# A change to a kernel

A Trainium2 kernel in raw Bass. Each change is traced through the code before it is run; then its result is given, and at the end why.

## The inputs

From the reference program:

~~~python
kernel_name = 'mk_cond_seq_d1_seqx_r4_0b3fc7'
_drawn_inputs = setup_inputs
def setup_inputs(seed: int=0):
    np.random.seed(seed)
    _w = jnp.asarray
    def _rec_inputs():
        import jax
        import jax.numpy as jnp
        _rk = jax.random.key(seed)
        x = -0.0003929 + 0.9999 * jax.random.normal(jax.random.fold_in(_rk, 1), (128, 64, 256), jnp.float32)
        _lenS = 64 - jax.random.randint(jax.random.fold_in(_rk, 7), (128,), 0, max(1, 64 // 4) + 1, jnp.int32)
        _lenS2 = 64 - jax.random.randint(jax.random.fold_in(_rk, 8), (128,), 0, max(1, 64 // 4) + 1, jnp.int32)
        cond_256 = -0.0209273 + 1.04763 * jax.random.normal(jax.random.fold_in(_rk, 11), (128, 64), jnp.float32)
        return (x, cond_256)
    x, cond_256 = _rec_inputs()
    def _L0_cond_setup():
        import jax, jax.numpy as jnp
        import numpy as np
        EPS = 1e-06
        def act_quant(x):
            scale = 127.0 / jnp.clip(jnp.max(jnp.abs(x), axis=-1, keepdims=True), 1e-05, None)
            return jnp.clip(jnp.round(x * scale), -128.0, 127.0) / scale
        def weight_quant(w):
            scale = 1.0 / jnp.clip(jnp.mean(jnp.abs(w)), 1e-05, None)
            return jnp.clip(jnp.round(w * scale), -1.0, 1.0) / scale
        key = jax.random.key(seed)
        k0, k1, k2, k3, k4 = jax.random.split(key, 5)
        B, S, D, FF, C = (4, 1024, 256, 1024, 64)
        return {'x': jax.random.normal(k0, (B, S, D), jnp.float32), 'cond': jax.random.normal(k1, (B, C), jnp.float32), 'norm_w': jax.random.normal(k2, (D, C), jnp.float32) * 0.02, 'up_w': jax.random.normal(k3, (2 * FF, D), jnp.float32) * 0.02, 'down_w': jax.random.normal(k4, (D, FF), jnp.float32) * 0.02}
    _L0_cond_all = _L0_cond_setup()
    _L0_cond_in = {k: v for k, v in _L0_cond_all.items() if k in ('norm_w', 'up_w', 'down_w')}
    del _L0_cond_all
    return {'x': x, 'cond_256': cond_256, 'L0_cond_norm_w': _L0_cond_in['norm_w'], 'L0_cond_up_w': _L0_cond_in['up_w'], 'L0_cond_down_w': _L0_cond_in['down_w']}
def setup_inputs(seed=0):
    import zlib
    import numpy as np
    out = dict(_drawn_inputs(seed))
    spreads = {}
    factors = {'cond_256': 8.0, 'L0_cond_norm_w': 8.0}
    for name, (base, spread) in spreads.items():
        noise = np.random.default_rng([zlib.crc32(name.encode()), seed]).standard_normal(out[name].shape)
        drawn = base * np.exp(spread * noise) if base else spread * noise
        out[name] = jnp.asarray(drawn.astype(out[name].dtype))
    for name, factor in factors.items():
        out[name] = (out[name] * factor).astype(out[name].dtype)
    return out
~~~

## The kernel

This version passes the check below. Parts that the changes do not touch are left out, as marked.

~~~python
import concourse.bass as bass
from concourse import mybir
from contextlib import ExitStack
UNROLL = 4
class Tile:
    def __init__(self, place, turn=0):
        self.place, self.turn = place, turn
        self.t = UNROLL * turn + place
        self.par = place % 2
        self.slot = place % UNROLL
        self.loads = turn + place // UNROLL + 1
    def before(self, n):
        return Tile(self.place - n, self.turn)
    def after(self, n):
        return Tile(self.place + n, self.turn)
    def has_before(self, n):
        return not isinstance(self.turn, int) or self.t >= n
def cond_bitlinear_ffn(nc: bass.Bass, x, condT, norm_wT, up_w, down_wT, out):
    fp32, fp16, bf16 = mybir.dt.float32, mybir.dt.float16, mybir.dt.bfloat16
    int16, int32 = mybir.dt.int16, mybir.dt.int32
    ALU, ACT, AX = mybir.AluOpType, mybir.ActivationFunctionType, mybir.AxisListType
    P = 128
    B, S, D = x.shape
    C = condT.shape[0]
    FF = up_w.shape[0] // 2
    KD = D // P
    NF = FF // P
    TOK = 512
    NG = TOK // P
    NT = B * S // TOK
    BT = TOK // S
    SP_B = P // BT
    VAL, GATE = 0, 1
    HALF = NG // 2
    PAIRS = NF // 2
    PARTS = [(0, 2), (2, 4), (4, 6), (6, 8)]
    EPS = 1e-6
    QMIN = 1e-5
    TINY = 1e-30
    W_TOP, H_TOP = 2.0 ** 14, 2.0 ** 10
    EXP_BITS = 0x7F800000
# ... lines 42 to 44 left out
    with ctx:
        def sb(name, shape, dt):
            return ctx.enter_context(nc.sbuf_tensor(name, shape, dt))
        def pb(name, shape, dt=fp32):
            return ctx.enter_context(nc.psum_tensor(name, shape, dt))
        def sem(name):
            return ctx.enter_context(nc.semaphore(name))
        ident = sb("ident", [P, P], fp32)
# ... lines 53 to 55 left out
        cond_sb = sb("cond_sb", [C, B], fp32)
        norm_sb = sb("norm_sb", [C, D], fp32)
        scaleT = sb("scaleT", [P, KD, B], fp32)
# ... lines 59 to 62 left out
        w_nat = sb("w_nat", [P, NF, 2, D], fp32)
        wmax = sb("wmax", [P, NF, 2], fp32)
        wpow = sb("wpow", [P, NF, 2], fp32)
        wrec = sb("wrec", [P, NF, 2], fp32)
# ... lines 67 to 76 left out
        drec = sb("drec", [P, 1], fp32)
        dmean127 = sb("dmean127", [P, 1], fp32)
        x_sb = sb("x_sb", [P, UNROLL, NG * D], fp32)
        squares_out = sb("squares_out", [P, NG, D], fp32)
        msq = sb("msq", [P, NG], fp32)
        msq_eps = sb("msq_eps", [P, NG], fp32)
        rms = sb("rms", [P, NG], fp32)
        xr = sb("xr", [P, NG, D], fp32)
        hT = sb("hT", [P, KD, TOK], fp32)
        h_hi = sb("h_hi", [P, 2, KD, TOK], fp16)
        h_lo = sb("h_lo", [P, 2, KD, TOK], fp16)
# ... lines 88 to 94 left out
        qscale = sb("qscale", [P, NG], fp32)
# ... lines 96 to 99 left out
        y_out = sb("y_out", [P, 2, NG * D], fp32)
        ps_gate = [pb(f"ps_gate{i}", [P, TOK]) for i in range(2)]
        ps_val = [pb(f"ps_val{i}", [P, TOK]) for i in range(2)]
        ps_xT = pb("ps_xT", [P, TOK])
        ps_mT = pb("ps_mT", [P, TOK])
        ps_sc = pb("ps_sc", [P, TOK])
        ps_y = pb("ps_y", [P, HALF * D])
        cond_loaded = sem("cond_loaded")
        w_loaded = [sem(f"w_loaded{c}") for c in range(NF)]
        dw_loaded = sem("dw_loaded")
        x_loaded = [sem(f"x_loaded{i}") for i in range(UNROLL)]
        y_stored = [sem(f"y_stored{i}") for i in range(2)]
        const_ready = sem("const_ready")
        rms_step = sem("rms_step")
        rms_ready = sem("rms_ready")
        hi_ready = sem("hi_ready")
        lo_ready = sem("lo_ready")
        y_summed = sem("y_summed")
        setup_step = sem("setup_step")
        wrec_ready = sem("wrec_ready")
        wsplit_ready = sem("wsplit_ready")
# ... lines 121 to 123 left out
        dsum_ready = sem("dsum_ready")
        dw_ready = sem("dw_ready")
        hT_ready = sem("hT_ready")
        h_ready = sem("h_ready")
        amax_ready = sem("amax_ready")
        part_ready = sem("part_ready")
        tmax_ready = sem("tmax_ready")
# ... lines 131 to 137 left out
        wscaled_ready = sem("wscaled_ready")
        whi_ready = sem("whi_ready")
        msq_ready = sem("msq_ready")
        xr_ready = sem("xr_ready")
        gelu_ready = sem("gelu_ready")
        q_ready = sem("q_ready")
        y_scaled = sem("y_scaled")
        wT_ready = sem("wT_ready")
        scale_ready = sem("scale_ready")
        smaxT_ready = sem("smaxT_ready")
        spowB_ready = sem("spowB_ready")
        dtotal_ready = sem("dtotal_ready")
        xT_ready = sem("xT_ready")
        gate_ready = sem("gate_ready")
        val_ready = sem("val_ready")
        amaxT_ready = sem("amaxT_ready")
        qscaleB_ready = sem("qscaleB_ready")
        y_ready = sem("y_ready")
        y_last_ready = sem("y_last_ready")
        W_BANKS = [ps_mT, ps_sc, ps_y]
        X0_BANKS = [ps_xT, ps_gate[1]]
        LAST_BANKS = ps_gate + ps_val
        W_AHEAD = 2
        W_GROUPS = [(0, 1), (1, 2), (2, 4), (4, 6), (6, 8)]
        GROUPS_FIRST = 3
        def group_of(c):
            return [g for g, (lo, hi) in enumerate(W_GROUPS) if lo <= c < hi][0]
        TURNS = (NT - 4) // UNROLL
# ... lines 166 to 168 left out
        def _(sp):
            sp.dma_start(cond_sb[:, :], condT).then_inc(cond_loaded, 16)
            sp.dma_start(norm_sb[:, :], norm_wT).then_inc(cond_loaded, 16)
            sp.dma_start(x_sb[:, 0, :], x_tiles[0, :, :]).then_inc(x_loaded[0], 16)
            w_chunks = up_w.rearrange("(s c p) d -> c p s d", s=2, p=P)
            for c in range(NF):
                sp.dma_start(w_nat[:, c, :, :], w_chunks[c, :, :, :]).then_inc(w_loaded[c], 16)
            sp.dma_start(x_sb[:, 1, :], x_tiles[1, :, :]).then_inc(x_loaded[1], 16)
            sp.dma_start(dw[:, :, :], down_wT.rearrange("(f p) d -> p f d", p=P)).then_inc(dw_loaded, 16)
            for t in range(2, UNROLL):
                sp.dma_start(x_sb[:, t, :], x_tiles[t, :, :]).then_inc(x_loaded[t], 16)
            def store_and_load(tile, load=True):
                sp.wait_ge(y_summed, 2 * tile.t + 2)
                sp.dma_start(out_tiles[bass.ds(tile.t, 1), :, :].rearrange("t p m -> p t m"),
                             y_out[:, tile.par:tile.par + 1, :]).then_inc(y_stored[tile.par], 16)
                if load:
                    sp.dma_start(x_sb[:, tile.slot:tile.slot + 1, :],
                                 x_tiles[bass.ds(tile.t + UNROLL, 1), :, :].rearrange("t p m -> p t m"))\
                        .then_inc(x_loaded[tile.slot], 16)
            with sp.Fori(0, NT // UNROLL - 1) as turn:
                for place in range(UNROLL):
                    store_and_load(Tile(place, turn))
            for t in range(NT - UNROLL, NT - 1):
                store_and_load(Tile(t), load=False)
            last = Tile(NT - 1)
            for half in range(2):
                cols = slice(half * HALF * D, (half + 1) * HALF * D)
                sp.wait_ge(y_last_summed, (half + 1) * HALF)
                sp.dma_start(out_tiles[last.t, :, cols], y_out[:, last.par, cols]).then_inc(y_stored[last.par], 16)
            sp.wait_ge(y_stored[0], 16 * (NT // 2))
            sp.wait_ge(y_stored[1], 16 * (NT // 2 + 1))
        @block.gpsimd
        def _(pool):
            nc.gpsimd.memset(ones[:, :], 1.0).then_inc(const_ready, 1)
            nc.gpsimd.memset(half_neg[:, :], -0.5).then_inc(const_ready, 1)
            nc.gpsimd.memset(eps[:, :], EPS).then_inc(const_ready, 1)
            nc.gpsimd.memset(ident[:, :], 0.0).then_inc(const_ready, 1)
            pool.wait_ge(const_ready, 4)
            nc.gpsimd.affine_select(out=ident[:, :], in_=ident[:, :], compare_op=ALU.not_equal, fill=1.0,
                                    base=0, pattern=[[-1, P]], channel_multiplier=1).then_inc(const_ready, 1)
            def rms_prep(tile):
                pool.wait_ge(msq_ready, tile.t + 1)
                nc.gpsimd.tensor_tensor(msq_eps[:, :], msq[:, :], eps[:, :], ALU.add).then_inc(rms_step, 1)
                pool.wait_ge(rms_step, tile.t + 1)
                nc.gpsimd.tensor_tensor(rms[:, :], msq_eps[:, :], half_neg[:, :], ALU.pow).then_inc(rms_ready, 1)
            def w_scale(c):
                pool.wait_ge(wrec_ready, group_of(c) + 1)
                nc.gpsimd.tensor_tensor(w_nat[:, c, :, :], w_nat[:, c, :, :],
                                        wrec[:, c, :].unsqueeze(2).broadcast_to([P, 2, D]), ALU.mult)\
                    .then_inc(wscaled_ready, 1)
            def low_part(tile, k):
                if k == 0 and tile.has_before(2):
                    pool.wait_ge(val_ready, NF * (tile.t - 1))
                pool.wait_ge(hi_ready, KD * tile.t + k + 1)
                nc.gpsimd.tensor_tensor(h_lo[:, tile.par, k, :], hT[:, k, :], h_hi[:, tile.par, k, :],
                                        ALU.subtract).then_inc(lo_ready, 1)
            def sum_y(tile, half):
                if half == 0 and tile.has_before(2):
                    pool.wait_ge(y_stored[tile.par], 8 * (tile.t - tile.par))
                pool.wait_ge(y_scaled, 2 * tile.t + half + 1)
                cols = slice(half * HALF * D, (half + 1) * HALF * D)
                nc.gpsimd.tensor_tensor(y_out[:, tile.par, cols], y_sc[:, half, :], x_sb[:, tile.slot, cols],
                                        ALU.add).then_inc(y_summed, 1)
            def step(tile, post=True, prep=True, old=True):
                if prep:
                    rms_prep(tile.after(1))
                if old:
                    sum_y(tile.before(2), 1)
                if prep:
                    for k in range(KD):
                        low_part(tile.after(1), k)
                if post:
                    sum_y(tile.before(1), 0)
            rms_prep(Tile(0))
            w_scale(0)
            w_scale(1)
            for k in range(KD):
                low_part(Tile(0), k)
            w_scale(2)
            w_scale(3)
            rms_prep(Tile(1))
            for c in range(4, NF):
                w_scale(c)
            for k in range(KD):
                low_part(Tile(1), k)
            step(Tile(1), old=False)
            with pool.Fori(0, TURNS) as turn:
                for j in range(UNROLL):
                    step(Tile(2 + j, turn))
            step(Tile(NT - 2))
            step(Tile(NT - 1), prep=False)
            sum_y(Tile(NT - 2), 1)
        @block.scalar
        def _(act):
            def squares(tile):
                if tile.has_before(1):
                    act.wait_ge(rms_ready, tile.t)
                act.wait_ge(x_loaded[tile.slot], 16 * tile.loads)
                for n in range(NG):
                    ins = nc.scalar.activation(squares_out[:, n, :], x_sb[:, tile.slot, n * D:(n + 1) * D], ACT.Square,
                                               scale=D ** -0.5, accum_out=msq[:, n:n + 1])
                ins.then_inc(msq_ready, 1)
            def scale_x(tile):
                if tile.has_before(1):
                    act.wait_ge(xT_ready, KD * tile.t)
                act.wait_ge(rms_ready, tile.t + 1)
                for n in range(NG):
                    ins = nc.scalar.activation(xr[:, n, :], x_sb[:, tile.slot, n * D:(n + 1) * D],
                                               ACT.Copy, scale=rms[:, n:n + 1])
                ins.then_inc(xr_ready, 1)
            def high_part(tile, k):
                if k == 0 and tile.has_before(2):
                    act.wait_ge(val_ready, NF * (tile.t - 1))
                    act.wait_ge(lo_ready, KD * (tile.t - 1))
                act.wait_ge(hT_ready, KD * tile.t + k + 1)
                nc.scalar.copy(h_hi[:, tile.par, k, :], hT[:, k, :]).then_inc(hi_ready, 1)
            def w_high(c):
                act.wait_ge(wT_ready, c + 1)
                nc.scalar.copy(w_hi[:, c, :, :, :].rearrange("p s k f -> p (s k f)"), W_BANKS[c % 3][:, :])\
                    .then_inc(whi_ready, 1)
            def gelu(tile, c):
                n = NF * tile.t + c
                if tile.has_before(1) or c >= 2:
                    act.wait_ge(h_ready, n - 1)
                if not tile.has_before(1):
                    act.wait_ge(comp_ready, group_of(c) + 1)
                act.wait_ge(gate_ready, n + 1)
                nc.scalar.activation(gel[:, c % 2, :], ps_gate[c % 2][:, :], ACT.Gelu,
                                     scale=comp[:, c, GATE:GATE + 1]).then_inc(gelu_ready, 1)
            def cast_q(tile, j):
                if tile.has_before(1):
                    act.wait_ge(y_ready, 2 * tile.t)
                act.wait_ge(qint_ready, PAIRS * tile.t + j + 1)
                nc.scalar.copy(q_bf[:, 2 * j:2 * j + 2, :], q_int[:, 2 * j:2 * j + 2, :]).then_inc(q_ready, 1)
            def scale_y(tile, half):
                if tile.has_before(1):
                    act.wait_ge(y_summed, 2 * tile.t + half - 1)
                act.wait_ge(y_ready, 2 * tile.t + half + 1)
                for g in range(HALF):
                    n = half * HALF + g
                    ins = nc.scalar.activation(y_sc[:, half, g * D:(g + 1) * D], ps_y[:, g * D:(g + 1) * D],
                                               ACT.Copy, scale=deq[:, tile.par, n:n + 1])
                ins.then_inc(y_scaled, 1)
            def step(tile, up=True, post=True, prep=True, old=True, first=False, second=False):
                for c in range(NF):
                    if c == 0 and old:
                        scale_y(tile.before(2), 1)
                    if c == NF - 1 and post:
                        scale_y(tile.before(1), 0)
                    if up:
                        gelu(tile, c)
                    if c == 0 and prep:
                        squares(tile.after(1))
                    if c == 1 and prep:
                        scale_x(tile.after(1))
                    if post:
                        for j in {2: [0], 3: [1, 2], 5: [3]}.get(c, []):
                            cast_q(tile.before(1), j)
                    if first and c + W_AHEAD < NF:
                        w_high(c + W_AHEAD)
                    if first and c == NF - 2:
                        act.wait_ge(dw_loaded, 16)
                        nc.scalar.activation(dw_abs[:, :, :], dw[:, :, :], ACT.Abs, accum_out=dsum[:, :])\
                            .then_inc(dsum_ready, 1)
                    if second and c == 0:
                        act.wait_ge(drec_ready, 1)
                        nc.scalar.activation(dw_int[:, :, :], dw[:, :, :], ACT.Copy, scale=drec[:, 0:1])\
                            .then_inc(dwint_ready, 1)
                    if c in (4, 6) and prep:
                        high_part(tile.after(1), (c - 4) // 2)
            act.wait_ge(const_ready, 2)
            nc.scalar.activation(table[:, :], half_neg[:, 0:1], ACT.Gelu).then_inc(table_ready, 1)
            squares(Tile(0))
            scale_x(Tile(0))
            w_high(0)
            for k in range(KD):
                high_part(Tile(0), k)
# ... lines 346 to 357 left out
        def _(dve):
            count = [0]
            def chain(ins):
                count[0] += 1
                ins.then_inc(setup_step, 1)
                dve.wait_ge(setup_step, count[0])
            def scale_power(dst, src, top):
                chain(nc.vector.tensor_scalar(dst, src, TINY, 1.0 / top, ALU.max, ALU.mult))
                chain(nc.vector.tensor_scalar(dst.bitcast(int32), dst.bitcast(int32), EXP_BITS, None,
                                              ALU.bitwise_and))
            def w_scales(g):
                lo, hi = W_GROUPS[g]
                for c in range(lo, hi):
                    dve.wait_ge(w_loaded[c], 16)
                    ins = nc.vector.tensor_reduce(wmax[:, c, :], w_nat[:, c, :, :], AX.X, ALU.max,
                                                  apply_absolute_value=True)
                chain(ins)
                scale_power(wpow[:, lo:hi, :], wmax[:, lo:hi, :], W_TOP)
                nc.vector.reciprocal(wrec[:, lo:hi, :], wpow[:, lo:hi, :]).then_inc(wrec_ready, 1)
            def compensation(g):
                lo, hi = W_GROUPS[g]
                nc.vector.tensor_scalar(comp[:, lo:hi, :], wpow[:, lo:hi, :], spow[:, 0:1], None, ALU.mult)\
                    .then_inc(comp_ready, 1)
            def w_low(c):
                dve.wait_ge(whi_ready, c + 1)
                nc.vector.tensor_tensor(w_lo[:, c, :, :, :].rearrange("p s k f -> p (s k f)"), W_BANKS[c % 3][:, :],
                                        w_hi[:, c, :, :, :].rearrange("p s k f -> p (s k f)"), ALU.subtract)\
                    .then_inc(wsplit_ready, 1)
            def cond_scale():
                dve.wait_ge(scale_ready, 1)
                chain(nc.vector.tensor_scalar(scaleT[:, :, :], ps_xT[:, 0:KD * B].rearrange("p (k b) -> p k b", k=KD),
                                              1.0, None, ALU.add))
                nc.vector.tensor_reduce(smax[:, :], scaleT[:, :, :], AX.XY, ALU.max,
                                        apply_absolute_value=True).then_inc(smax_ready, 1)
            def cond_power():
                dve.wait_ge(smaxT_ready, 1)
                chain(nc.vector.tensor_reduce(stop[:, 0:1], ps_val[0][0:1, 0:P], AX.X, ALU.max))
                chain(nc.vector.tensor_scalar(stop[:, 1:2], stop[:, 0:1], TINY, 1.0 / H_TOP, ALU.max, ALU.mult))
                nc.vector.tensor_scalar(stop[:, 2:3].bitcast(int32), stop[:, 1:2].bitcast(int32), EXP_BITS, None,
                                        ALU.bitwise_and).then_inc(spow_ready, 1)
            def cond_apply():
                dve.wait_ge(spowB_ready, 1)
                chain(nc.vector.tensor_copy(spow[:, :], ps_val[1][:, 0:1]))
                chain(nc.vector.reciprocal(srec[:, :], spow[:, :]))
                chain(nc.vector.tensor_scalar(scaleT[:, :, :], scaleT[:, :, :], srec[:, 0:1], None, ALU.mult))
            def down_weight_mean():
                dve.wait_ge(dtotal_ready, 1)
                chain(nc.vector.tensor_scalar(dmean[:, :], ps_sc[:, 0:1], 1.0 / (D * FF), QMIN, ALU.mult, ALU.max))
                nc.vector.reciprocal(drec[:, :], dmean[:, :]).then_inc(drec_ready, 1)
                chain(nc.vector.tensor_scalar(dmean127[:, :], dmean[:, :], 1.0 / 127.0, None, ALU.mult))
            def ternary_down_weights():
                dve.wait_ge(dwint_ready, 1)
                nc.vector.tensor_scalar(dw_q[:, :, :], dw_int[:, :, :], 1.0, -1.0, ALU.min, ALU.max)\
                    .then_inc(dw_ready, 1)
            def scale_hT(tile, k):
                if tile.has_before(1):
                    dve.wait_ge(lo_ready, KD * (tile.t - 1) + k + 1)
                dve.wait_ge(xT_ready, KD * tile.t + k + 1)
                bank = X0_BANKS[k] if not tile.has_before(1) else ps_xT
                s = scaleT[:, k, bass.ds(BT * tile.t, BT)]
                s = s.unsqueeze(1).unsqueeze(3).broadcast_to([P, NG, BT, SP_B])
                nc.vector.tensor_tensor(hT[:, k, :].rearrange("p (n b s) -> p n b s", n=NG, b=BT),
                                        bank[:, :].rearrange("p (n b s) -> p n b s", n=NG, b=BT),
                                        s, ALU.mult).then_inc(hT_ready, 1)
            def combine(tile, c):
                n = NF * tile.t + c
                if not tile.has_before(1):
                    dve.wait_ge(comp_ready, group_of(c) + 1)
                dve.wait_ge(gelu_ready, n + 1)
                dve.wait_ge(val_ready, n + 1)
                nc.vector.scalar_tensor_tensor(act_h[:, tile.par, c, :], ps_val[c % 2][:, :], comp[:, c, VAL:VAL + 1],
                                               gel[:, c % 2, :], ALU.mult, ALU.mult).then_inc(h_ready, 1)
            def part_max(tile, i):
                lo, hi = PARTS[i]
                dve.wait_ge(h_ready, NF * tile.t + hi)
                nc.vector.tensor_reduce(amax_part[:, i, :], act_h[:, tile.par, lo:hi, :].rearrange("p c t -> p t c"),
                                        AX.X, ALU.max, apply_absolute_value=True).then_inc(part_ready, 1)
# ... lines 435 to 441 left out
            def token_scales(tile):
                dve.wait_ge(amaxT_ready, tile.t + 1)
                nc.vector.tensor_reduce(tmax[:, :], ps_mT[:, :].rearrange("p (n f) -> p n f", n=NG), AX.X,
                                        ALU.max).then_inc(tmax_ready, 1)
                dve.wait_ge(tmax_ready, tile.t + 1)
                nc.vector.tensor_scalar(tclip[:, :], tmax[:, :], QMIN, None, ALU.max).then_inc(tscale_step, 1)
                dve.wait_ge(tscale_step, 2 * tile.t + 1)
                nc.vector.reciprocal(trec[:, :], tclip[:, :]).then_inc(tscale_step, 1)
                nc.vector.tensor_scalar(deq[:, tile.par, :], tclip[:, :], dmean127[:, 0:1], None, ALU.mult)
                dve.wait_ge(tscale_step, 2 * tile.t + 2)
                nc.vector.tensor_scalar(qscale[:, :], trec[:, :], 127.0, None, ALU.mult).then_inc(qscale_ready, 1)
            def quantise(tile, j):
                if tile.has_before(1):
                    dve.wait_ge(q_ready, PAIRS * (tile.t - 1) + j + 1)
                dve.wait_ge(qscaleB_ready, tile.t + 1)
                nc.vector.tensor_tensor(q_int[:, 2 * j:2 * j + 2, :], act_h[:, tile.par, 2 * j:2 * j + 2, :],
                                        ps_sc[:, :].unsqueeze(1).broadcast_to([P, 2, TOK]), ALU.mult)\
                    .then_inc(qint_ready, 1)
            def step(tile, up=True, post=True, prep=True, first=False, second=False):
                for c in range(NF):
                    if up:
                        combine(tile, c)
                    if first and c + W_AHEAD < NF:
                        w_low(c + W_AHEAD)
                    if first and c + GROUPS_FIRST < len(W_GROUPS):
                        w_scales(c + GROUPS_FIRST)
                        compensation(c + GROUPS_FIRST)
                    if c == 0 and post:
                        token_scales(tile.before(1))
                    if post:
                        for j in {1: [0], 2: [1, 2], 4: [3]}.get(c, []):
                            quantise(tile.before(1), j)
                    if second and c == 4:
                        ternary_down_weights()
                    if c in (3, 5) and prep:
                        scale_hT(tile.after(1), (c - 3) // 2)
                    if c % 2 == 1 and up:
                        part_max(tile, c // 2)
            cond_scale()
            w_scales(0)
            cond_power()
            w_scales(1)
            cond_apply()
            w_low(0)
            for k in range(KD):
                scale_hT(Tile(0), k)
            compensation(0)
            compensation(1)
            w_scales(2)
# ... lines 491 to 502 left out
            for j in range(PAIRS):
                quantise(last, j)
            dve.wait_ge(y_stored[last.par], 8 * (last.t - last.par))
            for n in range(NG):
                dve.wait_ge(y_last_ready, n + 1)
                cols = slice(n * D, (n + 1) * D)
                nc.vector.scalar_tensor_tensor(y_out[:, last.par, cols], LAST_BANKS[n][:, 0:D],
                                               deq[:, last.par, n:n + 1], x_sb[:, last.slot, cols],
                                               ALU.mult, ALU.add).then_inc(y_last_summed, 1)
        @block.tensor
        def _(pe):
            def transpose_x(tile, k):
                if k == 0:
                    pe.wait_ge(xr_ready, tile.t + 1)
                if tile.has_before(1):
                    pe.wait_ge(hT_ready, KD * tile.t + k)
                bank = ps_xT if tile.has_before(1) else X0_BANKS[k]
                for n in range(NG):
                    ins = nc.tensor.transpose(bank[:, n * P:(n + 1) * P], xr[:, n, k * P:(k + 1) * P], ident[:, :])
                ins.then_inc(xT_ready, 1)
            def transpose_w(c):
                pe.wait_ge(wscaled_ready, c + 1)
                if c >= 3:
                    pe.wait_ge(wsplit_ready, c - 2)
                for s in (VAL, GATE):
                    for k in range(KD):
                        col = (s * KD + k) * P
                        ins = nc.tensor.transpose(W_BANKS[c % 3][:, col:col + P], w_nat[:, c, s, k * P:(k + 1) * P],
                                                  ident[:, :])
                ins.then_inc(wT_ready, 1)
            def project(bank, tile, c, s, first):
                for k in range(KD):
                    if first:
# ... lines 536 to 544 left out
            def up_chunk(tile, c):
                n = NF * tile.t + c
                later = tile.has_before(1) or c >= 2
                if later:
                    pe.wait_ge(gelu_ready, n - 1)
                project(ps_gate[c % 2][:, :], tile, c, GATE, c == 0).then_inc(gate_ready, 1)
                if later:
                    pe.wait_ge(h_ready, n - 1)
                project(ps_val[c % 2][:, :], tile, c, VAL, False).then_inc(val_ready, 1)
            def transpose_amax(tile):
                pe.wait_ge(amax_ready, (len(PARTS) - 1) * (tile.t + 1))
                if tile.has_before(1):
                    pe.wait_ge(tmax_ready, tile.t)
                for n in range(NG):
                    ins = nc.tensor.transpose(ps_mT[:, n * P:(n + 1) * P], amax[:, tile.par, n * P:(n + 1) * P],
                                              ident[:, :])
                ins.then_inc(amaxT_ready, 1)
            def spread_qscale(tile):
                pe.wait_ge(qscale_ready, tile.t + 1)
                if tile.has_before(1):
                    pe.wait_ge(qint_ready, PAIRS * tile.t)
                for n in range(NG):
                    ins = nc.tensor.transpose(ps_sc[:, n * P:(n + 1) * P], qscale[:, n:n + 1].broadcast_to([P, P]),
                                              ident[:, :])
                ins.then_inc(qscaleB_ready, 1)
            def down(tile, half):
                if half == 0 and not tile.has_before(1):
                    pe.wait_ge(dw_ready, 1)
                if half == 0:
                    pe.wait_ge(q_ready, PAIRS * (tile.t + 1))
                if half == 1 or tile.has_before(1):
                    pe.wait_ge(y_scaled, 2 * tile.t + half)
                for g in range(HALF):
                    n = half * HALF + g
                    for f in range(NF):
                        ins = nc.tensor.matmul(ps_y[:, g * D:(g + 1) * D], q_bf[:, f, n * P:(n + 1) * P],
                                               dw_q[:, f, :], start=(f == 0), stop=(f == NF - 1))
                ins.then_inc(y_ready, 1)
            def step(tile, up=True, post=True, prep=True, first=False):
                for c in range(NF):
                    if first:
                        pe.wait_ge(wsplit_ready, c + 1)
                    if up:
                        up_chunk(tile, c)
                    if first and c + W_AHEAD < NF:
                        transpose_w(c + W_AHEAD)
                    if c == 0 and post:
                        transpose_amax(tile.before(1))
                    if c == 1 and post:
                        spread_qscale(tile.before(1))
                    if c == 2 and prep:
                        transpose_x(tile.after(1), 0)
                    if c == 4 and prep:
                        transpose_x(tile.after(1), 1)
                    if c >= NF - 2 and post:
                        down(tile.before(1), c - (NF - 2))
            pe.wait_ge(const_ready, 5)
            pe.wait_ge(cond_loaded, 32)
            for k in range(KD):
                ins = nc.tensor.matmul(ps_xT[:, k * B:(k + 1) * B], norm_sb[:, k * P:(k + 1) * P], cond_sb[:, :],
                                       start=True, stop=True)
            ins.then_inc(scale_ready, 1)
            pe.wait_ge(smax_ready, 1)
            nc.tensor.transpose(ps_val[0][0:1, 0:P], smax[:, :], ident[:, :]).then_inc(smaxT_ready, 1)
            pe.wait_ge(spow_ready, 1)
            nc.tensor.matmul(ps_val[1][:, 0:1], ones[0:1, :], stop[:, 2:3], start=True, stop=True)\
                .then_inc(spowB_ready, 1)
            transpose_w(0)
            for k in range(KD):
                transpose_x(Tile(0), k)
            transpose_w(1)
            step(Tile(0), post=False, first=True)
            pe.wait_ge(dsum_ready, 1)
            nc.tensor.matmul(ps_sc[:, 0:1], ones[:, :], dsum[:, :], start=True, stop=True).then_inc(dtotal_ready, 1)
            step(Tile(1))
            with pe.Fori(0, TURNS) as turn:
# ... lines 621 to 626 left out
            spread_qscale(last)
            pe.wait_ge(gelu_ready, NF * NT)
            pe.wait_ge(h_ready, NF * NT)
            for j in range(PAIRS):
                pe.wait_ge(q_ready, PAIRS * last.t + j + 1)
                for n in range(NG):
                    for f in range(2 * j, 2 * j + 2):
                        ins = nc.tensor.matmul(LAST_BANKS[n][:, 0:D], q_bf[:, f, n * P:(n + 1) * P], dw_q[:, f, :],
                                               start=(f == 0), stop=(f == NF - 1))
                    if j == PAIRS - 1:
                        ins.then_inc(y_last_ready, 1)
def kernel(x, cond_256, L0_cond_norm_w, L0_cond_up_w, L0_cond_down_w):
    import numpy as _np
    import concourse.bacc as _bacc
    from concourse import mybir as _mybir
    from concourse.bass_utils import run_bass_kernel_spmd as _run
    nc = _bacc.Bacc("TRN2", target_bir_lowering=False, num_devices=1)
    laid_out = {
        "x": _np.ascontiguousarray(x),
        "condT": _np.ascontiguousarray(_np.asarray(cond_256).T),
        "norm_wT": _np.ascontiguousarray(_np.asarray(L0_cond_norm_w).T),
        "up_w": _np.ascontiguousarray(L0_cond_up_w),
        "down_wT": _np.ascontiguousarray(_np.asarray(L0_cond_down_w).T),
    }
    args = [nc.dram_tensor(name, a.shape, _mybir.dt.from_np(a.dtype), kind="ExternalInput").ap()
            for name, a in laid_out.items()]
    out = nc.dram_tensor("out", laid_out["x"].shape, _mybir.dt.float32, kind="ExternalOutput").ap()
    cond_bitlinear_ffn(nc, *args, out)
    r = _run(nc, [laid_out], core_ids=[0])
    return r.results[0]["out"]
~~~

## The check

Each version is built for the chip and then run in the instruction-level simulator with its race detector on. The run must end, and the outputs must be finite and agree with the reference within bounds. A version can fail by a data race, a semaphore race, a deadlock, NaN or inf, wrong values, a read of memory that it has not written, or a refusal by the build. The simulator fills memory that was never written with NaN and refuses most reads of bytes that still belong to an earlier tile. The race detector takes semaphore waits and drains, with what follows from them, as order. Queue order serves between TensorE's matmuls and transposes, except in the row-tile case below; on another engine it does not order a compute instruction's write after an earlier compute instruction's read, whatever the distance. It also counts as data races, when nothing orders them, two engines on one PSUM bank and 32-partition quadrant, reads included; two matmuls from different row tiles of one tiling mode into one bank and quadrant; and two Pool instructions in which different Q7 cores both read or both write the same 16 partitions, the cores being counted from each operand's start partition. A wait on an engine's compute instruction covers its earlier compute instructions. Most reads of SBUF or PSUM bytes last written under another tensor's name are refused, padding included.

## Change 1, to the kernel above

~~~diff
--- before.py
+++ after.py
@@ -15,7 +15,7 @@
         return Tile(self.place + n, self.turn)
     def has_before(self, n):
         return not isinstance(self.turn, int) or self.t >= n
-def cond_bitlinear_ffn(nc: bass.Bass, x, condT, norm_wT, up_w, down_wT, out):
+def cond_bitlinear_ffn(nc: bass.Bass, x, xT, condT, norm_wT, up_w, down_wT, out):
     fp32, fp16, bf16 = mybir.dt.float32, mybir.dt.float16, mybir.dt.bfloat16
     int16, int32 = mybir.dt.int16, mybir.dt.int32
     ALU, ACT, AX = mybir.AluOpType, mybir.ActivationFunctionType, mybir.AxisListType
@@ -77,11 +77,13 @@
         drec = sb("drec", [P, 1], fp32)
         dmean127 = sb("dmean127", [P, 1], fp32)
         x_sb = sb("x_sb", [P, UNROLL, NG * D], fp32)
+        xT_sb = sb("xT_sb", [P, UNROLL, KD * TOK], fp32)
         squares_out = sb("squares_out", [P, NG, D], fp32)
         msq = sb("msq", [P, NG], fp32)
         msq_eps = sb("msq_eps", [P, NG], fp32)
         rms = sb("rms", [P, NG], fp32)
-        xr = sb("xr", [P, NG, D], fp32)
+        scale_now = sb("scale_now", [P, 2, KD, BT], fp32)
+        xs = sb("xs", [P, KD, TOK], fp32)
         hT = sb("hT", [P, KD, TOK], fp32)
         h_hi = sb("h_hi", [P, 2, KD, TOK], fp16)
         h_lo = sb("h_lo", [P, 2, KD, TOK], fp16)
@@ -100,7 +102,7 @@
         y_out = sb("y_out", [P, 2, NG * D], fp32)
         ps_gate = [pb(f"ps_gate{i}", [P, TOK]) for i in range(2)]
         ps_val = [pb(f"ps_val{i}", [P, TOK]) for i in range(2)]
-        ps_xT = pb("ps_xT", [P, TOK])
+        ps_rms = pb("ps_rms", [P, TOK])
         ps_mT = pb("ps_mT", [P, TOK])
         ps_sc = pb("ps_sc", [P, TOK])
         ps_y = pb("ps_y", [P, HALF * D])
@@ -108,12 +110,13 @@
         w_loaded = [sem(f"w_loaded{c}") for c in range(NF)]
         dw_loaded = sem("dw_loaded")
         x_loaded = [sem(f"x_loaded{i}") for i in range(UNROLL)]
+        xT_loaded = [sem(f"xT_loaded{i}") for i in range(UNROLL)]
         y_stored = [sem(f"y_stored{i}") for i in range(2)]
         const_ready = sem("const_ready")
         rms_step = sem("rms_step")
         rms_ready = sem("rms_ready")
-        hi_ready = sem("hi_ready")
         lo_ready = sem("lo_ready")
+        xs_ready = sem("xs_ready")
         y_summed = sem("y_summed")
         setup_step = sem("setup_step")
         wrec_ready = sem("wrec_ready")
@@ -124,6 +127,8 @@
         dsum_ready = sem("dsum_ready")
         dw_ready = sem("dw_ready")
         hT_ready = sem("hT_ready")
+        xs0_ready = sem("xs0_ready")
+        scale_now_ready = sem("scale_now_ready")
         h_ready = sem("h_ready")
         amax_ready = sem("amax_ready")
         part_ready = sem("part_ready")
@@ -138,7 +143,8 @@
         wscaled_ready = sem("wscaled_ready")
         whi_ready = sem("whi_ready")
         msq_ready = sem("msq_ready")
-        xr_ready = sem("xr_ready")
+        w0_scaled = sem("w0_scaled")
+        hi_ready = sem("hi_ready")
         gelu_ready = sem("gelu_ready")
         q_ready = sem("q_ready")
         y_scaled = sem("y_scaled")
@@ -147,7 +153,7 @@
         smaxT_ready = sem("smaxT_ready")
         spowB_ready = sem("spowB_ready")
         dtotal_ready = sem("dtotal_ready")
-        xT_ready = sem("xT_ready")
+        rmsB_ready = sem("rmsB_ready")
         gate_ready = sem("gate_ready")
         val_ready = sem("val_ready")
         amaxT_ready = sem("amaxT_ready")
@@ -155,7 +161,6 @@
         y_ready = sem("y_ready")
         y_last_ready = sem("y_last_ready")
         W_BANKS = [ps_mT, ps_sc, ps_y]
-        X0_BANKS = [ps_xT, ps_gate[1]]
         LAST_BANKS = ps_gate + ps_val
         W_AHEAD = 2
         W_GROUPS = [(0, 1), (1, 2), (2, 4), (4, 6), (6, 8)]
@@ -173,10 +178,14 @@
             w_chunks = up_w.rearrange("(s c p) d -> c p s d", s=2, p=P)
             for c in range(NF):
                 sp.dma_start(w_nat[:, c, :, :], w_chunks[c, :, :, :]).then_inc(w_loaded[c], 16)
+                if c == 1:
+                    sp.dma_start(xT_sb[:, 0, :], xT[0, :, :]).then_inc(xT_loaded[0], 16)
             sp.dma_start(x_sb[:, 1, :], x_tiles[1, :, :]).then_inc(x_loaded[1], 16)
+            sp.dma_start(xT_sb[:, 1, :], xT[1, :, :]).then_inc(xT_loaded[1], 16)
             sp.dma_start(dw[:, :, :], down_wT.rearrange("(f p) d -> p f d", p=P)).then_inc(dw_loaded, 16)
             for t in range(2, UNROLL):
                 sp.dma_start(x_sb[:, t, :], x_tiles[t, :, :]).then_inc(x_loaded[t], 16)
+                sp.dma_start(xT_sb[:, t, :], xT[t, :, :]).then_inc(xT_loaded[t], 16)
             def store_and_load(tile, load=True):
                 sp.wait_ge(y_summed, 2 * tile.t + 2)
                 sp.dma_start(out_tiles[bass.ds(tile.t, 1), :, :].rearrange("t p m -> p t m"),
@@ -185,6 +194,10 @@
                     sp.dma_start(x_sb[:, tile.slot:tile.slot + 1, :],
                                  x_tiles[bass.ds(tile.t + UNROLL, 1), :, :].rearrange("t p m -> p t m"))\
                         .then_inc(x_loaded[tile.slot], 16)
+                    sp.wait_ge(hT_ready, KD * (tile.t + 1))
+                    sp.dma_start(xT_sb[:, tile.slot:tile.slot + 1, :],
+                                 xT[bass.ds(tile.t + UNROLL, 1), :, :].rearrange("t p m -> p t m"))\
+                        .then_inc(xT_loaded[tile.slot], 16)
             with sp.Fori(0, NT // UNROLL - 1) as turn:
                 for place in range(UNROLL):
                     store_and_load(Tile(place, turn))
@@ -210,12 +223,24 @@
                 pool.wait_ge(msq_ready, tile.t + 1)
                 nc.gpsimd.tensor_tensor(msq_eps[:, :], msq[:, :], eps[:, :], ALU.add).then_inc(rms_step, 1)
                 pool.wait_ge(rms_step, tile.t + 1)
+                if tile.has_before(1):
+                    pool.wait_ge(rmsB_ready, tile.t)
                 nc.gpsimd.tensor_tensor(rms[:, :], msq_eps[:, :], half_neg[:, :], ALU.pow).then_inc(rms_ready, 1)
             def w_scale(c):
                 pool.wait_ge(wrec_ready, group_of(c) + 1)
                 nc.gpsimd.tensor_tensor(w_nat[:, c, :, :], w_nat[:, c, :, :],
                                         wrec[:, c, :].unsqueeze(2).broadcast_to([P, 2, D]), ALU.mult)\
                     .then_inc(wscaled_ready, 1)
+            def scale_xT(tile, k):
+                if k == 0:
+                    pool.wait_ge(xT_loaded[tile.slot], 16 * tile.loads)
+                    pool.wait_ge(scale_now_ready, tile.t + 1)
+                pool.wait_ge(hT_ready, KD * (tile.t - 1) + k + 1)
+                s = scale_now[:, tile.par, k, :].unsqueeze(1).unsqueeze(3).broadcast_to([P, NG, BT, SP_B])
+                nc.gpsimd.tensor_tensor(xs[:, k, :].rearrange("p (n b s) -> p n b s", n=NG, b=BT),
+                                        xT_sb[:, tile.slot, k * TOK:(k + 1) * TOK]
+                                        .rearrange("p (n b s) -> p n b s", n=NG, b=BT),
+                                        s, ALU.mult).then_inc(xs_ready, 1)
             def low_part(tile, k):
                 if k == 0 and tile.has_before(2):
                     pool.wait_ge(val_ready, NF * (tile.t - 1))
@@ -236,18 +261,23 @@
                     sum_y(tile.before(2), 1)
                 if prep:
                     for k in range(KD):
+                        scale_xT(tile.after(1), k)
+                    for k in range(KD):
                         low_part(tile.after(1), k)
                 if post:
                     sum_y(tile.before(1), 0)
             rms_prep(Tile(0))
-            w_scale(0)
             w_scale(1)
             for k in range(KD):
                 low_part(Tile(0), k)
             w_scale(2)
             w_scale(3)
             rms_prep(Tile(1))
-            for c in range(4, NF):
+            for c in range(4, 6):
+                w_scale(c)
+            for k in range(KD):
+                scale_xT(Tile(1), k)
+            for c in range(6, NF):
                 w_scale(c)
             for k in range(KD):
                 low_part(Tile(1), k)
@@ -268,14 +298,12 @@
                     ins = nc.scalar.activation(squares_out[:, n, :], x_sb[:, tile.slot, n * D:(n + 1) * D], ACT.Square,
                                                scale=D ** -0.5, accum_out=msq[:, n:n + 1])
                 ins.then_inc(msq_ready, 1)
-            def scale_x(tile):
-                if tile.has_before(1):
-                    act.wait_ge(xT_ready, KD * tile.t)
-                act.wait_ge(rms_ready, tile.t + 1)
-                for n in range(NG):
-                    ins = nc.scalar.activation(xr[:, n, :], x_sb[:, tile.slot, n * D:(n + 1) * D],
-                                               ACT.Copy, scale=rms[:, n:n + 1])
-                ins.then_inc(xr_ready, 1)
+            def w_scale(c):
+                act.wait_ge(wrec_ready, group_of(c) + 1)
+                for s in (VAL, GATE):
+                    ins = nc.scalar.activation(w_nat[:, c, s, :], w_nat[:, c, s, :], ACT.Copy,
+                                               scale=wrec[:, c, s:s + 1])
+                ins.then_inc(w0_scaled, 1)
             def high_part(tile, k):
                 if k == 0 and tile.has_before(2):
                     act.wait_ge(val_ready, NF * (tile.t - 1))
@@ -319,8 +347,6 @@
                         gelu(tile, c)
                     if c == 0 and prep:
                         squares(tile.after(1))
-                    if c == 1 and prep:
-                        scale_x(tile.after(1))
                     if post:
                         for j in {2: [0], 3: [1, 2], 5: [3]}.get(c, []):
                             cast_q(tile.before(1), j)
@@ -339,7 +365,7 @@
             act.wait_ge(const_ready, 2)
             nc.scalar.activation(table[:, :], half_neg[:, 0:1], ACT.Gelu).then_inc(table_ready, 1)
             squares(Tile(0))
-            scale_x(Tile(0))
+            w_scale(0)
             w_high(0)
             for k in range(KD):
                 high_part(Tile(0), k)
@@ -385,7 +411,7 @@
                     .then_inc(wsplit_ready, 1)
             def cond_scale():
                 dve.wait_ge(scale_ready, 1)
-                chain(nc.vector.tensor_scalar(scaleT[:, :, :], ps_xT[:, 0:KD * B].rearrange("p (k b) -> p k b", k=KD),
+                chain(nc.vector.tensor_scalar(scaleT[:, :, :], ps_rms[:, 0:KD * B].rearrange("p (k b) -> p k b", k=KD),
                                               1.0, None, ALU.add))
                 nc.vector.tensor_reduce(smax[:, :], scaleT[:, :, :], AX.XY, ALU.max,
                                         apply_absolute_value=True).then_inc(smax_ready, 1)
@@ -409,16 +435,25 @@
                 dve.wait_ge(dwint_ready, 1)
                 nc.vector.tensor_scalar(dw_q[:, :, :], dw_int[:, :, :], 1.0, -1.0, ALU.min, ALU.max)\
                     .then_inc(dw_ready, 1)
+            def take_scale(tile):
+                if tile.has_before(2):
+                    dve.wait_ge(xs_ready, KD * (tile.t - 2))
+                nc.vector.tensor_scalar(scale_now[:, tile.par, :, :], scaleT[:, :, bass.ds(BT * tile.t, BT)],
+                                        1.0, None, ALU.mult).then_inc(scale_now_ready, 1)
+            def scale_x0T(k):
+                dve.wait_ge(xT_loaded[0], 16)
+                s = scaleT[:, k, 0:BT].unsqueeze(1).unsqueeze(3).broadcast_to([P, NG, BT, SP_B])
+                nc.vector.tensor_tensor(xs[:, k, :].rearrange("p (n b s) -> p n b s", n=NG, b=BT),
+                                        xT_sb[:, 0, k * TOK:(k + 1) * TOK].rearrange("p (n b s) -> p n b s", n=NG, b=BT),
+                                        s, ALU.mult).then_inc(xs0_ready, 1)
             def scale_hT(tile, k):
                 if tile.has_before(1):
                     dve.wait_ge(lo_ready, KD * (tile.t - 1) + k + 1)
-                dve.wait_ge(xT_ready, KD * tile.t + k + 1)
-                bank = X0_BANKS[k] if not tile.has_before(1) else ps_xT
-                s = scaleT[:, k, bass.ds(BT * tile.t, BT)]
-                s = s.unsqueeze(1).unsqueeze(3).broadcast_to([P, NG, BT, SP_B])
-                nc.vector.tensor_tensor(hT[:, k, :].rearrange("p (n b s) -> p n b s", n=NG, b=BT),
-                                        bank[:, :].rearrange("p (n b s) -> p n b s", n=NG, b=BT),
-                                        s, ALU.mult).then_inc(hT_ready, 1)
+                    dve.wait_ge(xs_ready, KD * (tile.t - 1) + k + 1)
+                else:
+                    dve.wait_ge(xs0_ready, k + 1)
+                dve.wait_ge(rmsB_ready, tile.t + 1)
+                nc.vector.tensor_tensor(hT[:, k, :], xs[:, k, :], ps_rms[:, :], ALU.mult).then_inc(hT_ready, 1)
             def combine(tile, c):
                 n = NF * tile.t + c
                 if not tile.has_before(1):
@@ -468,6 +503,8 @@
                         compensation(c + GROUPS_FIRST)
                     if c == 0 and post:
                         token_scales(tile.before(1))
+                    if c == 0 and prep:
+                        take_scale(tile.after(1))
                     if post:
                         for j in {1: [0], 2: [1, 2], 4: [3]}.get(c, []):
                             quantise(tile.before(1), j)
@@ -480,11 +517,13 @@
             cond_scale()
             w_scales(0)
             cond_power()
+            cond_apply()
+            for k in range(KD):
+                scale_x0T(k)
+                scale_hT(Tile(0), k)
+                if k == 0:
+                    w_low(0)
             w_scales(1)
-            cond_apply()
-            w_low(0)
-            for k in range(KD):
-                scale_hT(Tile(0), k)
             compensation(0)
             compensation(1)
             w_scales(2)
@@ -511,17 +550,21 @@
                                                ALU.mult, ALU.add).then_inc(y_last_summed, 1)
         @block.tensor
         def _(pe):
-            def transpose_x(tile, k):
-                if k == 0:
-                    pe.wait_ge(xr_ready, tile.t + 1)
-                if tile.has_before(1):
-                    pe.wait_ge(hT_ready, KD * tile.t + k)
-                bank = ps_xT if tile.has_before(1) else X0_BANKS[k]
+            def spread(bank, column):
                 for n in range(NG):
-                    ins = nc.tensor.transpose(bank[:, n * P:(n + 1) * P], xr[:, n, k * P:(k + 1) * P], ident[:, :])
-                ins.then_inc(xT_ready, 1)
+                    ins = nc.tensor.transpose(bank[:, n * P:(n + 1) * P], column[:, n:n + 1].broadcast_to([P, P]),
+                                              ident[:, :])
+                return ins
+            def spread_rms(tile):
+                pe.wait_ge(rms_ready, tile.t + 1)
+                if tile.has_before(1):
+                    pe.wait_ge(hT_ready, KD * tile.t)
+                spread(ps_rms, rms).then_inc(rmsB_ready, 1)
             def transpose_w(c):
-                pe.wait_ge(wscaled_ready, c + 1)
+                if c == 0:
+                    pe.wait_ge(w0_scaled, 1)
+                else:
+                    pe.wait_ge(wscaled_ready, c)
                 if c >= 3:
                     pe.wait_ge(wsplit_ready, c - 2)
                 for s in (VAL, GATE):
@@ -563,10 +606,7 @@
                 pe.wait_ge(qscale_ready, tile.t + 1)
                 if tile.has_before(1):
                     pe.wait_ge(qint_ready, PAIRS * tile.t)
-                for n in range(NG):
-                    ins = nc.tensor.transpose(ps_sc[:, n * P:(n + 1) * P], qscale[:, n:n + 1].broadcast_to([P, P]),
-                                              ident[:, :])
-                ins.then_inc(qscaleB_ready, 1)
+                spread(ps_sc, qscale).then_inc(qscaleB_ready, 1)
             def down(tile, half):
                 if half == 0 and not tile.has_before(1):
                     pe.wait_ge(dw_ready, 1)
@@ -593,15 +633,13 @@
                     if c == 1 and post:
                         spread_qscale(tile.before(1))
                     if c == 2 and prep:
-                        transpose_x(tile.after(1), 0)
-                    if c == 4 and prep:
-                        transpose_x(tile.after(1), 1)
+                        spread_rms(tile.after(1))
                     if c >= NF - 2 and post:
                         down(tile.before(1), c - (NF - 2))
             pe.wait_ge(const_ready, 5)
             pe.wait_ge(cond_loaded, 32)
             for k in range(KD):
-                ins = nc.tensor.matmul(ps_xT[:, k * B:(k + 1) * B], norm_sb[:, k * P:(k + 1) * P], cond_sb[:, :],
+                ins = nc.tensor.matmul(ps_rms[:, k * B:(k + 1) * B], norm_sb[:, k * P:(k + 1) * P], cond_sb[:, :],
                                        start=True, stop=True)
             ins.then_inc(scale_ready, 1)
             pe.wait_ge(smax_ready, 1)
@@ -610,8 +648,7 @@
             nc.tensor.matmul(ps_val[1][:, 0:1], ones[0:1, :], stop[:, 2:3], start=True, stop=True)\
                 .then_inc(spowB_ready, 1)
             transpose_w(0)
-            for k in range(KD):
-                transpose_x(Tile(0), k)
+            spread_rms(Tile(0))
             transpose_w(1)
             step(Tile(0), post=False, first=True)
             pe.wait_ge(dsum_ready, 1)
@@ -635,6 +672,10 @@
                                                start=(f == 0), stop=(f == NF - 1))
                     if j == PAIRS - 1:
                         ins.then_inc(y_last_ready, 1)
+def tiles_transposed(x):
+    tokens, groups = 512, 4
+    t = x.reshape(-1, tokens // groups, groups, x.shape[-1] // 128, 128)
+    return t.transpose(0, 4, 3, 2, 1).reshape(t.shape[0], 128, -1).copy()
 def kernel(x, cond_256, L0_cond_norm_w, L0_cond_up_w, L0_cond_down_w):
     import numpy as _np
     import concourse.bacc as _bacc
@@ -643,6 +684,7 @@
     nc = _bacc.Bacc("TRN2", target_bir_lowering=False, num_devices=1)
     laid_out = {
         "x": _np.ascontiguousarray(x),
+        "xT": tiles_transposed(_np.ascontiguousarray(x)),
         "condT": _np.ascontiguousarray(_np.asarray(cond_256).T),
         "norm_wT": _np.ascontiguousarray(_np.asarray(L0_cond_norm_w).T),
         "up_w": _np.ascontiguousarray(L0_cond_up_w),
~~~

### Trace

1. Hunks in order.
- Signature: new DRAM input `xT`.
- Buffers: adds `xT_sb` (4 slots of 1024 fp32, 16 KiB) and `scale_now` (128 B); `xs` replaces `xr` at equal size. Bank `ps_xT` becomes `ps_rms`.
- Semaphores: adds `xT_loaded[4]`, `xs_ready`, `xs0_ready`, `scale_now_ready`, `w0_scaled`, `rmsB_ready`; drops `xr_ready`, `xT_ready`; `X0_BANKS` goes.
- SP: loads of `xT_sb` at start and in the loop, the latter behind `hT_ready`.
- Pool: `rms_prep` waits `rmsB_ready`; new `scale_xT`; `w_scale(0)` leaves; the order of the setup changes.
- ACT: `scale_x` goes, `w_scale(0)` arrives.
- DVE: `take_scale`, `scale_x0T`, a new `scale_hT`, and setup order.
- PE: `spread_rms` replaces `transpose_x`; `transpose_w` waits change.
- Host: `tiles_transposed`.

2. Shapes: B=128, S=64, D=256, so KD=2, NF=8, NT=16, BT=8, SP_B=16, TURNS=3. `tiles_transposed` reshapes to (16,128,4,2,128) as (t,p,n,k,d) and transposes to (t,d,k,n,p), flattened to [16,128,1024]. Column k*512+n*128+p matches `xT_sb[:, slot, k*TOK:(k+1)*TOK]` viewed as (n b s) with p = b*16+s. Token p*4+n has batch p//16, which agrees with the broadcast, if `x_tiles` (left out) is laid out that way. Shapes close.

3. Does moving `w_scale(0)` to ACT leave a race? DVE `w_scales(0)` waits `w_loaded[0]`, reduces, chains, and its reciprocal increments `wrec_ready` to 1. ACT waits `wrec_ready` >= 1 and writes `w_nat[:, 0, s, :]` in place over exactly its own input, with a [P,1] scale. PE's `pe.wait_ge(w0_scaled, 1)` follows the second activation and covers the first. Pool then makes `wscaled_ready` 1 for c=1, 2 for c=2, so `pe.wait_ge(wscaled_ready, c)` is the right count. Closed.

4. Can setup for tile 0 finish? PE writes the condition product into `ps_rms[:, 0:256]`; DVE reads it in `cond_scale` under `scale_ready`, chained, then `smax_ready`. PE waits `smax_ready` before reusing the bank in `spread_rms(Tile(0))`, so that bank is ordered. `cond_power` and `cond_apply` need only `smaxT_ready` and `spowB_ready`, both posted by PE before `transpose_w(0)`. ACT squares tile 0, Pool raises `rms_ready` to 1, PE spreads and raises `rmsB_ready` to 1.

5. DVE then runs `scale_x0T(0)` (xs0_ready 1), `scale_hT(Tile(0), 0)` (waits xs0 1, rmsB 1; hT_ready 1), `w_low(0)` (waits whi_ready 1, from ACT's `w_high(0)` after `transpose_w(0)`), `scale_x0T(1)`, `scale_hT(Tile(0), 1)` (hT_ready 2), and only then `w_scales(1)`. Pool's `w_scale(1)` waits `wrec_ready` 2; nothing before `w_scales(1)` on DVE needs Pool's weights. PE's `transpose_w(1)` comes after `spread_rms(Tile(0))`, so there is no cycle there.

6. Are `xs` and `rms` safe on reuse? Pool's `scale_xT(Tile(1), k)` waits `hT_ready` >= 2*0+k+1, so tile 0's read of `xs[:, k]` is done. `rms_prep(Tile(1))` waits `rmsB_ready` >= 1 before overwriting `rms`. `spread_rms(Tile(1))` waits `hT_ready` >= 2, so both reads of `ps_rms` are over. All three close.

7. Who increments `scale_now_ready`, and how often? The only call printed is in the DVE step: `if c == 0 and prep: take_scale(tile.after(1))`. The setup list has `scale_x0T` for tile 0, reading `scaleT` directly, and no `take_scale(Tile(0))`. The left-out DVE lines are unchanged from a program that had no `take_scale`, so they add no direct call. Step(Tile(0)) gives `take_scale(Tile(1))`: count 1. Step(Tile(1)) gives tile 2: count 2. So after tile t's scale is copied the count is t.

8. What does the consumer ask? `pool.wait_ge(scale_now_ready, tile.t + 1)`. For Tile(1) that is >= 2, while tile 1's own copy makes it 1. The companion count treats tile 0 as absent: `dve.wait_ge(xs_ready, KD * (tile.t - 2))` for tile 3 is 2, exactly tile 1's two `xs` increments. So the two sides number differently. Is that merely a late start, or a cycle?

9. Follow it. The second increment sits in DVE step(Tile(1)) at c=0, behind all of step(Tile(0)). In step(Tile(0)), at c=3, DVE issues `scale_hT(Tile(1), 0)`, which waits `xs_ready` >= 2*0+0+1 = 1. The sole source of `xs_ready` is Pool's `scale_xT`, whose first call is `scale_xT(Tile(1), 0)`. That call is stopped at `scale_now_ready` >= 2. DVE waits on Pool, and Pool waits on an increment later in DVE's own stream.

10. Could something loosen this? Pool reaches the wait after `w_scale(5)`, and `w_scale(6)`, `w_scale(7)` and `low_part(Tile(1), k)` all stand behind it. Even without the c=3 wait, `combine(Tile(1), 0)` needs tile 1's projections, which need those low parts. `take_scale` has no other caller, and `xT_loaded[1]` reaching 16 does not help. PE also stalls at `transpose_w(6)` on `wscaled_ready` >= 6. The chain holds on every schedule.

11. Remaining places. SP's in-loop load waits `hT_ready` >= KD*(t+1), with tile t's `xs` already consumed by then, so `xT_sb` reuse is ordered. `scale_xT` and `low_part` on Pool use operands starting at partition 0, so each core keeps its 16 partitions; neither touches PSUM, which the Trainium skill forbids to GpSimd. DVE's `scale_hT` has one PSUM input, allowed. The `spread` helper keeps the same transposes. No earlier race appears in what runs before the stall.

12. Weighing: setup completes and tile 0's hT is made without a conflict. Then Pool waits for a second `scale_now_ready` that DVE can post only after Pool has supplied `xs`. This is certain and comes during tile 0's step, before any output is stored. The forecast is a deadlock.

Verdict before the run: it deadlocks (chance of passing: 3 in 100).

### Result

The version deadlocked.

~~~text
DeadlockException: Deadlock detected!
simulate(): machine quiescent with 7 timeline(s) still parked — deadlock:
  Core 0: PL waits for DVE, DVE waits for PL.
  The program has branches, so an instruction said to be still to come may never run.
  Core 0: PL is stuck at I-211 (EventSemaphore, just before kernel.py:240): scale_now_ready (Sem136) is 1 and must be >= 2. DVE I-1266 (TensorScalarPtr, kernel.py:441) would add 1, but comes 32 instructions after I-1207, where DVE is stuck; 5 more instructions would add to it.
  Core 0: DVE is stuck at I-1207 (EventSemaphore, just before kernel.py:456): xs_ready (Sem124) is 0 and must be >= 1. PL I-212 (TensorTensor, kernel.py:240) would add 1, but comes 1 instruction after I-211, where PL is stuck; 13 more instructions would add to it.
  Core 0: ACT is stuck at I-487 (TensorCopy, kernel.py:315): wT_ready (Sem156) is 6 and must be >= 7. PE I-2125 (Matmult, kernel.py:573) would add 1, but comes 4 instructions after I-2121, where PE is stuck; 1 more instruction would add to it.
  Core 0: PE is stuck at I-2121 (EventSemaphore, just before kernel.py:573): wscaled_ready (Sem148) is 5 and must be >= 6. PL I-216 (TensorTensor, kernel.py:231) would add 1, but comes 3 instructions after I-211, where PL is stuck; 1 more instruction would add to it.
  Core 0: SP is stuck at I-3556 (FusedRegOps, just before kernel.py:191): y_summed (Sem125) is 0 and must be >= 2. PL I-240 (TensorTensor, kernel.py:255) would add 1, but comes 16 instructions after I-211, where PL is stuck; 13 more instructions would add to it.
~~~

## Trying a fix

Steps 7 to 9 found this: the message's Pool wait, `scale_now_ready` 1 against 2, is step 8's count, and DVE's `xs_ready` 0 against 1 closes step 9's cycle. Tile t needs `tile.t`; copying tile 0 as well would only add an unread copy.

~~~diff
--- before.py
+++ after.py
@@ -235,5 +235,5 @@
                 if k == 0:
                     pool.wait_ge(xT_loaded[tile.slot], 16 * tile.loads)
-                    pool.wait_ge(scale_now_ready, tile.t + 1)
+                    pool.wait_ge(scale_now_ready, tile.t)
                 pool.wait_ge(hT_ready, KD * (tile.t - 1) + k + 1)
                 s = scale_now[:, tile.par, k, :].unsqueeze(1).unsqueeze(3).broadcast_to([P, NG, BT, SP_B])
~~~

Tile 1's copy makes the count 1, which now releases `scale_xT(Tile(1), 0)`; tile t's copy makes it t, so the wait still covers the bytes read. Reuse of a `scale_now` half stays behind `xs_ready` at `KD * (tile.t - 2)`, which already omits tile 0. The steady loop and the last tiles have not yet run, so a hidden race or a wrong value there remains the risk; the printed waits traced through them close. Chance of passing: 88 in 100.

The patched version passed the check.

The run confirms that asking for tile t's own copy ends the deadlock, and that the loop and the last tiles, which the failing run never reached, pass the check; the patched version was not run on a chip. The patch cures the fault, adds no order, and gives up no part of the change. The passing run shows no other printed place in need of mending. That tile t's copy makes the count t in the loop rests on left-out calls of DVE's `step`; the passing run bears it out.

## Why change 1 failed

The rule, from the code: a wait on a counting semaphore can ask only for increments that can come without anything the waiter does after that wait. Before the change, DVE's `scale_hT` read `scaleT` directly in its own stream, so no count of copies had to match.

A chip would hang too: the code's waits are unsatisfiable in any timing, and the Trainium skill's page on debugging hangs lists an unsatisfiable set of semaphore waits as a cause.

The trace in hindsight. Steps 7 to 9 decided it, and they hold. Step 10 placed Pool's stop after `w_scale(5)` and PE's at `transpose_w(6)`, as the run then showed. Step 12's "setup completes" says too much: it holds for what tile 0's `hT` needs, but Pool's setup stops before `w_scale(6)`, so the last two weight chunks are never scaled.

Step 2 rested on the left-out `x_tiles`, and step 7 on the left-out DVE lines being without a direct `take_scale` call. The failing run's count bears out the latter as far as the stall, and the patched version's passing values bear out the tile layout. Step 11's orderings past the stall were first run in the patched version, which showed no second fault.

To carry over. When a change adds a per-tile semaphore and some tile takes another path without the increment, recount the increments made by tile t against each wait's threshold. Then check whether the increment that the wait asks for stands, directly or through other engines, behind something that the waiter does only after that wait.
